# A change to a kernel

A Trainium2 kernel in raw Bass. Each change is traced through the code before it is run; then its result is given, and at the end why.

## The inputs

The reference program's inputs, by name, type and shape:

~~~text
x: float32 [4, 512, 256]
ctx_1024: float32 [4, 512, 256]
g_xattn: float32 [2]
g_ffn: float32 [2]
L0_xattn_W_q: float32 [256, 256]
L0_xattn_W_k: float32 [256, 256]
L0_xattn_W_v: float32 [256, 256]
L0_xattn_W_o: float32 [256, 256]
L0_ffn_scores: float32 [1024, 8]
L0_ffn_expert_weights: float32 [1024, 2]
L0_ffn_expert_indices: int32 [1024, 2]
L0_ffn_w1: float32 [8, 256, 1024]
L0_ffn_w2: float32 [8, 1024, 256]
L0_ffn_bias: float32 [256]
L1_xattn_Wq: float32 [256, 256]
L1_xattn_bq: float32 [256]
L1_xattn_Wk: float32 [256, 256]
L1_xattn_bk: float32 [256]
L1_xattn_Wv: float32 [256, 256]
L1_xattn_bv: float32 [256]
L1_xattn_Wo: float32 [256, 256]
L1_xattn_bo: float32 [256]
L1_ffn_w_gate: float32 [768, 256]
L1_ffn_w_up: float32 [768, 256]
L1_ffn_w_down: float32 [256, 768]
~~~

## The kernel

This version passes the check below. Parts that the changes do not touch are left out, as marked.

~~~python
from contextlib import ExitStack
import numpy as np
# ... lines 3 to 8 stand in the diff
U16 = mybir.dt.uint16
U32 = mybir.dt.uint32
ALU = mybir.AluOpType
ACT = mybir.ActivationFunctionType
AX = mybir.AxisListType
P = 128
D = 256
KC = D // P
B, S = 4, 512
NT = B * S // P
TB = S // P
H, DK = 16, 16
G = 4
NG = H // G
# ... lines 23 to 28 left out
QF = 768
QC = QF // P
# ... lines 31 to 33 left out
ROWS = 6 * DK
RUNS = [(0, 3), (3, 2), (5, 1)]
MAGIC = 1.5 * 2.0 ** 23
ROOT_BITS = float(0x5f3759df)
QMAX = 32767.0
TINY = 1e-12
# ... lines 40 to 48 stand in the diff
        def sb(name, shape, dt=F32):
            return ctx.enter_context(nc.sbuf_tensor(name, shape, dt))
# ... lines 51 to 64 stand in the diff
        ones = sb("ones", [P, P])
        gates = sb("gates", [P, 4])
        tg = sb("tg", [P, 4])
        bias_row = sb("bias_row", [P, D])
# ... lines 69 to 77 left out
        MX = sb("MX", [P, 2, TB, G])
        MP = sb("MP", [P, TB, PARTS, G], BF16)
        MD = sb("MD", [P, TB, G])
        MR = sb("MR", [PARTS * G, 2, S], BF16)
        rden = sb("rden", [P, TB, G])
# ... lines 83 to 92 left out
        before = sb("before", [P, ROUTED, E])
# ... lines 94 to 102 left out
        cm = sb("cm", [P, 2])
        cmx = sb("cmx", [P, 64])
        table = sb("table", [P, 1])
        gcol = sb("gcol", [P, 2])
        gcol_int = sb("gcol_int", [P, 2], I16)
        gcol_steps = sb("gcol_steps", [P, 2], U16)
        ws = sb("ws", [P, 3, 3, QC * D // BLOCK])
# ... lines 110 to 112 left out
        ones_tile = sb("ones_tile", [P, PARTS * H * S // P], BF16)
        W1 = BIG[:, 0:E * KC * FF]
        W2 = BIG[:, E * KC * FF:2 * E * KC * FF]
        QS = BIG[:, 28672:32768].bitcast(BF16).rearrange("p (g h t) -> p g h t", g=NG, h=G)
        KS = KSt[:, :].rearrange("p (g h t) -> p g h t", g=NG, h=G)
        OALL = BIG[:, 24576:28672].rearrange("p (i n) -> p i n", i=NT)
        at = 0
        CT = BIG[:, at:at + 4096].rearrange("p (c t) -> p c t", c=KC); at += 4096
        XNT = BIG[:, at:at + 1024].rearrange("p (c t) -> p c t", c=KC); at += 1024
        PT = BIG[:, at:at + 3072].bitcast(BF16).rearrange("p (j r t) -> p j r t", j=4, r=PARTS); at += 3072
        VBS = BIG[:, at:at + B * TB * H * (DK + 1)].rearrange("p (b t h d) -> p b t h d", b=B, t=TB, h=H); at += B * TB * H * (DK + 1)
        VB_ONES = VBS.rearrange("p b t h d -> p (b t h) d")[:, :, DK:DK + 1]
        RB = BIG[:, at:at + 1024].rearrange("p (j t) -> p j t", j=2); at += 1024
        AW = BIG[:, at:at + 1536].rearrange("p (c n) -> p c n", c=3 * KC); at += 1536
        assert at <= E * KC * FF
        assert E * KC * FF <= 24576 - 3 * QC * D
# ... lines 129 to 135 stand in the diff
        ones_dram = nc.dram_tensor("ones_rows_kept", (PARTS, NG, G, S), BF16).ap()
        xs_dram = nc.dram_tensor("slot_rows", ((SLOT_TILES + 1) * P, D), F32).ap()
        ys_dram = nc.dram_tensor("slot_results", ((SLOT_TILES + 1) * P, D), F32).ap()
        x_in = [sem(f"x_in{b}") for b in range(B)]
# ... lines 140 to 155 left out
        dve_link = sem("dve_link")
# ... lines 157 to 224 left out
        qwt_ready = sem("qwt_ready")
        col_max = sem("col_max")
        max_spread = sem("max_spread")
        nx_ready = sem("nx_ready")
        nx_turned = sem("nx_turned")
        nxt_ready = sem("nxt_ready")
# ... lines 231 to 236 stand in the diff
        qw_step = sem("qw_step")
        up_int = sem("up_int")
        sig_round = sem("sig_round")
        gate_scaled = sem("gate_scaled")
        o_scaled = sem("o_scaled")
        sig_done = sem("sig_done")
        prod_done = sem("prod_done")
# ... lines 244 to 247 left out
        def moe_buffers():
            return dict(
# ... lines 250 to 252 left out
                w1=Pt[:, :].rearrange("p (q c n) -> p q c n", q=2, c=KC),
                ht=[OT[:, :, :].rearrange("p q t -> p (q t)").rearrange("p (c n) -> p c n", c=FC),
                    VS[:, :, :, :, :].rearrange("p g t h d -> p (g t h d)")[:, 0:FF].rearrange("p (c n) -> p c n", c=FC)],
                got=BIG[:, 24576:28672].rearrange("p (k i n) -> p k i n", k=TOPK, i=ROUTED),
            )
# ... lines 258 to 270 stand in the diff
            w = Q["raw"][:, k * QC * D:(k + 1) * QC * D]
            return w, w.rearrange("p (b n) -> p b n", n=BLOCK), QC * D // BLOCK
        M = moe_buffers()
        Q = quant_buffers()
        def bank(i, k=1):
            return PS[:, i:i + k, :].rearrange("p a b -> p (a b)")
        ST = [bank(0, 2), bank(2, 2)]
        PV = bank(6)
        RING = [bank(4), bank(5), bank(7)]
# ... lines 280 to 300 left out
        def qk_bank(c):
            return bank(2 + c)
        def value_rows(p):
            return VBS[:, p]
        def context(layer, p):
            b = ORDER[layer][p]
            return CT[:, :, b * S:(b + 1) * S]
        def weight(layer, which):
            return AW[:, which * KC:(which + 1) * KC, :]
        def normed(layer, p):
            return XN[:, TB * ORDER[layer][p]:TB * ORDER[layer][p] + TB, :]
        linked = [0]
        def link(eng, ins):
            linked[0] += 1
            ins.then_inc(dve_link, 1)
            eng.wait_ge(dve_link, linked[0])
        def wait(eng, s, value):
            if not isinstance(value, int) or value > 0:
                eng.wait_ge(s, value)
# ... lines 320 to 324 left out
        def over_tiles(eng, body, last=3):
# ... lines 326 to 328 left out
            for t in range(SLOT_TILES - last, SLOT_TILES):
                body(t // 2, t % 2, t)
        assert SLOT_TILES % 2 == 1
        def piece(ap, i):
# ... lines 333 to 342 stand in the diff
            return halves(Q["sig"][:, i % SIGS, :]) if i else gcol[:, 1:2]
# ... lines 344 to 352 stand in the diff
            return PS[:, 2 * (j % 2):2 * (j % 2) + 2, :]
        assert QC % 2 == 0 and PIECES == BANKS // 2
        W0_AT = 2 * TB + 2
        W2_AT = BANKS * 3 // 4
        PAIRS_SOON = 3
        def pairs_at(i):
# ... lines 359 to 364 stand in the diff
        FFN_A, FFN_B = range(0, 10), range(10, NT)
        FFN_PARTS = {"ffn_a": FFN_A, "ffn_b": FFN_B}
        ACT_B = range(13, NT)
        def x_tiles(some):
            return [x_tile(1, i) for i in some]
        def x_tile(layer, i):
            return TB * ORDER[layer][i // TB] + i % TB
# ... lines 372 to 387 left out
        def load_context(eng, layer, p):
            b = ORDER[layer][p]
# ... lines 390 to 397 left out
        def _(sp):
            def store_part(layer, kind, p, c):
# ... lines 400 to 402 left out
                for half in range(2):
                    sp.dma_start(qk_dram[layer, which, p, 2 * c + half].rearrange("r p t -> p r t"),
                                 PT[half * G * DK:(half + 1) * G * DK, j, :, :]).then_inc(part_out[j], 16)
# ... lines 406 to 511 left out
            def load_v(layer, b, g):
                sp.dma_start(VS[:, g], v_dram[layer, b, :, :, G * g:G * g + G, :]).then_inc(v_stack[g], 16)
# ... lines 514 to 530 left out
            def load_x(b):
                sp.dma_start(X[:, TB * b:TB * b + TB, :], io["x"][b]).then_inc(x_in[b], 16)
# ... lines 533 to 542 left out
            sp.dma_start(WO[:, :, :], io["attn_w"][0, 3]).then_inc(wo_in, 16)
# ... lines 544 to 564 left out
            sp.dma_start(WO[:, :, :], io["attn_w"][1, 3]).then_inc(wo_in, 16)
# ... lines 566 to 589 left out
            for i in range(NT):
                sp.wait_ge(y_final, i + 1)
                sp.dma_start(out[i // TB, (i % TB) * P:(i % TB + 1) * P, :], X[:, i, :]).then_inc(stored, 16)
            sp.wait_ge(stored, 16 * NT)
        @block.gpsimd
        def _(gp):
# ... lines 596 to 599 left out
            gp.memset(magic[:, 0:1], MAGIC).then_inc(gp_consts, 1)
            gp.memset(magic[:, 1:2], -MAGIC).then_inc(gp_consts, 1)
# ... lines 602 to 617 left out
            def low_part(layer, kind, p, c):
                gp.wait_ge(mid_done, made(layer, kind, p, c) + 1)
                gp.tensor_tensor(part_of(kind, p, c, 2), RB[:, c, :], part_of(kind, p, c, 1), ALU.subtract).then_inc(lo_done, 1)
# ... lines 621 to 657 left out
            def split_max(n, g):
# ... lines 659 to 661 left out
                wait(gp, max_turned, s)
                gp.tensor_tensor(MP[:, :, 0, :], MX[:, q, :, :], zero, ALU.subtract).then_inc(max_link, 1)
                gp.wait_ge(max_link, 3 * s + 1)
                gp.tensor_tensor(MD[:, :, :], MX[:, q, :, :], MP[:, :, 0, :], ALU.subtract).then_inc(max_link, 1)
                gp.wait_ge(max_link, 3 * s + 2)
                gp.tensor_tensor(MP[:, :, 1, :], MD[:, :, :], zero, ALU.subtract).then_inc(max_link, 1)
                gp.wait_ge(max_link, 3 * s + 3)
                gp.tensor_tensor(MP[:, :, 2, :], MD[:, :, :], MP[:, :, 1, :], ALU.subtract).then_inc(max_parts, 1)
            def route_tiles():
                steps = 0
                gp.wait_ge(ranks_taken, 1)
                gp.memset(before[:, 0, :], 0.0).then_inc(tile_sums, 1)
                for i in range(1, ROUTED):
                    steps += 1
                    gp.wait_ge(tile_sums, steps)
                    gp.tensor_tensor(before[:, i, :], before[:, i - 1, :], totals[:, i - 1, :], ALU.add).then_inc(tile_sums, 1)
                gp.wait_ge(tile_sums, ROUTED)
                gp.tensor_tensor(rt[0][:, :], before[:, ROUTED - 1, :], totals[:, ROUTED - 1, :], ALU.add).then_inc(tile_sums, 1)
                gp.wait_ge(tile_sums, ROUTED + 1)
                gp.tensor_scalar(rt[1][:, :], rt[0][:, :], 1.0 / P, (P - 1) / (2.0 * P), ALU.mult, ALU.add).then_inc(tile_sums, 1)
                gp.wait_ge(tile_sums, ROUTED + 2)
                gp.tensor_scalar(rt[1][:, :], rt[1][:, :], MAGIC, 1.0, ALU.add, ALU.mult).then_inc(tile_sums, 1)
                gp.wait_ge(tile_sums, ROUTED + 3)
                gp.tensor_scalar(rt[1][:, :], rt[1][:, :], -MAGIC, 1.0, ALU.add, ALU.mult).then_inc(tile_sums, 1)
            def route_upto():
                gp.wait_ge(tile_sums, ROUTED + 4)
                gp.tensor_copy(upto[:, 0:1], rt[1][:, 0:1]).then_inc(tile_sums, 1)
                for e in range(1, E):
                    gp.wait_ge(tile_sums, ROUTED + 4 + e)
                    gp.tensor_tensor(upto[:, e:e + 1], upto[:, e - 1:e], rt[1][:, e:e + 1], ALU.add).then_inc(tile_sums, 1)
# ... lines 692 to 701 left out
            def load_experts(n, g, first, last):
                if last:
                    load_w2(gp, g, w2_in)
                elif not first:
                    load_w1(NG * (n - 1) + g)
                elif g == 0:
                    route_tiles()
                elif g == 3:
                    route_upto()
                elif g == 2:
# ... lines 712 to 715 left out
                elif g == 1:
# ... lines 717 to 730 left out
            for i in range(NT):
                if i == 0:
                    gp.wait_ge(x_upd, NT)
                gp.tensor_tensor(X[:, i, :], X[:, i, :], bias_row[:, :], ALU.add).then_inc(biased, 1)
# ... lines 735 to 737 left out
            gp.wait_ge(tg_bias, 3)
            gp.wait_ge(xn_ready, NORMS_BEFORE_FFN)
            def add_bias(n, g, first, last):
                for i in range(TB * g, TB * g + TB) if first else ():
# ... lines 742 to 748 stand in the diff
                scale = ws[:, k, 1, 0:nb].unsqueeze(2).to_broadcast([P, nb, BLOCK])
                gp.tensor_tensor(wb, wb, factor, ALU.mult).then_inc(qw_step, 1)
                for first, op0, second, op1 in ((MAGIC, ALU.add, 1.0, ALU.mult),
                                                (MAGIC + 7.0, ALU.min, MAGIC - 8.0, ALU.max),
                                                (-MAGIC, ALU.add, 1.0, ALU.mult)):
                    steps += 1
                    gp.wait_ge(qw_step, steps)
                    gp.tensor_scalar(w, w, first, second, op0, op1).then_inc(qw_step, 1)
# ... lines 757 to 762 stand in the diff
            load_weight(act, 0, 2, awv_in)
            load_context(act, 0, 1)
            load_weight(act, 0, 0, awq_in)
            load_context(act, 0, 2)
# ... lines 767 to 773 left out
            def high_part(layer, kind, p, c):
                act.wait_ge(qk_done, made(layer, kind, p, c) + 1)
                wait(act, part_out[slot(kind, p, c)], landed(layer, kind, p))
# ... lines 777 to 779 left out
                else:
                    act.activation(part_of(kind, p, c, 0), qk_bank(c), ACT.Copy).then_inc(hi_done, 1)
            def middle_part(layer, kind, p, c):
                act.wait_ge(r_done, made(layer, kind, p, c) + 1)
                act.activation(part_of(kind, p, c, 1), RB[:, c, :], ACT.Copy).then_inc(mid_done, 1)
# ... lines 785 to 789 left out
            def copy_xnt(layer, p, c):
# ... lines 791 to 793 left out
                act.activation(XNT[:, c, :], bank(c), ACT.Copy).then_inc(xnt_evac, 1)
            def write_back(b):
                act.wait_ge(back_shift, 1)
                for i in range(TB * b, TB * b + TB):
                    act.activation(XN[:, i, :], X[:, i, :], ACT.Identity, scale=rstd[:, i:i + 1],
                                   bias=shift[:, i:i + 1]).then_inc(xn_ready, 1)
            def take_half(layer, p, half):
                act.wait_ge(v_done, 2 * (B * layer + p) + half + 1)
                act.activation(value_rows(p)[:, 2 * half:2 * half + 2, :, 0:DK].rearrange("p t h d -> p (t h) d"),
                               bank(6).rearrange("p (t d) -> p t d", d=DK), ACT.Copy).then_inc(v_taken, 1)
# ... lines 804 to 915 left out
            def copy_out(s, q):
                act.wait_ge(pv_done, 4 * (s + 1))
                wait(act, ot_turned, s - 1)
                act.activation(OT[:, q, :], PV, ACT.Copy).then_inc(ot_ready, 1)
            def copy_max(n, g, turned):
                act.wait_ge(max_turned, NG * n + g + 1)
                wait(act, max_rows[(g + 2) % NG], 16 * (n + g // 2))
                act.activation(MR[:, g % 2, :], turned[0:PARTS * G, 0:S // 2].bitcast(BF16),
                               ACT.Copy).then_inc(max_copied, 1)
# ... lines 925 to 927 left out
            def attention(layer):
                def batch(n, first, last):
                    for g in range(NG):
                        s = NG * n + g
                        for kc in range(TB):
                            u = 4 * s + kc
                            for half in range(2):
                                act.wait_ge(st_done, 2 * u + half + 1)
                                wait(act, pv_done, u - 1)
                                act.activation(PP[:, 2 * (kc % 2) + half, :, :].rearrange("p h t -> p (h t)"),
                                               ST[half], ACT.Exp, scale=DK ** -0.5).then_inc(exp_done, 1)
# ... lines 939 to 942 left out
                                load_max_rows(n + (g + 1) // NG, (g + 1) % NG)
                            if last and g >= 2:
                                copy_turned(layer, TB * (g - 2) + kc, 4)
                over_batches(act, layer, batch)
# ... lines 947 to 954 stand in the diff
                wait(act, out_done, t - 1)
                act.activation(TT[:, i % 2, :], bank(source)[:, 0:D], ACT.Copy).then_inc(on_evac, 1)
            def write_norm(some):
                for i in some:
                    t = x_tile(1, i)
                    act.activation(XF[:, t, :], X[:, t, :], ACT.Identity, scale=rstd[:, i:i + 1],
# ... lines 961 to 974 left out
            def expert_tile(m, q, t):
# ... lines 976 to 978 left out
                act.activation(M["ys"][:, q, :], bank(4 + q)[:, 0:D], ACT.Copy).then_inc(ys_ready, 1)
            def gelu(m, q, ahead, t):
                nq = (q + ahead) % 2
                for half in range(2):
                    act.wait_ge(h_done, 2 * (2 * m + q + ahead) + half + 1)
                    act.activation(M["ht"][nq][:, 4 * half:4 * half + 4, :].rearrange("p c n -> p (c n)"),
                                   bank(2 * nq + half), ACT.Gelu).then_inc(gelu_done, 1)
# ... lines 986 to 998 left out
            def copy_nx(p):
                b = ORDER[1][p]
                for c in range(KC):
                    act.wait_ge(nx_turned, KC * p + c + 1)
                    act.activation(Q["xt"][:, c, b * S:(b + 1) * S], bank(p % 2 * 2 + c), ACT.Copy).then_inc(nxt_ready, 1)
# ... lines 1004 to 1013 left out
            for p in range(B):
                b = ORDER[1][p]
                for c in range(KC):
# ... lines 1017 to 1046 stand in the diff
                    wait(act, sig_round, i - SIGS)
                    act.activation(sig_piece(i - 1), whole_piece(i - 1), ACT.Sigmoid,
                                   scale=sc[:, S_G:S_G + 1]).then_inc(sig_done, 1)
                for j in pairs_at(i):
# ... lines 1051 to 1058 stand in the diff
            for i in range(NT):
                act.activation(tokens(i), tokens(i), ACT.Identity, scale=sc[:, F_O:F_O + 1],
                               bias=magic[:, 0:1]).then_inc(o_scaled, 1)
        @block.vector
        def _(dve):
            def route_slots():
# ... lines 1065 to 1069 left out
                dve.tensor_tensor(slots[:, :, :], hot[:, :, 0, :], hot[:, :, 1, :], ALU.add).then_inc(onehots, 1)
# ... lines 1071 to 1075 left out
            def route_places():
                dve.wait_ge(tile_sums, ROUTED + 4 + E)
                link(dve, dve.tensor_tensor(rt[2][:, :], upto[:, :], rt[1][:, :], ALU.subtract))
                link(dve, dve.tensor_scalar(rt[3][:, :], rt[2][:, :], float(P), None, ALU.mult))
                link(dve, dve.tensor_tensor(place[:, :, :], place[:, :, :], before[:, :, :], ALU.add))
                link(dve, dve.tensor_tensor(place[:, :, :], place[:, :, :],
                                            rt[3][:, :].unsqueeze(1).to_broadcast([P, ROUTED, E]), ALU.add))
                for k in range(TOPK):
                    link(dve, dve.tensor_tensor(picked[:, :, :], place[:, :, :], hot[:, :, k, :], ALU.mult))
                    link(dve, dve.tensor_reduce(posf[:, k, :], picked[:, :, :], AX.X, ALU.add))
                    if k == 0:
                        link(dve, dve.tensor_tensor(place[:, :, :], place[:, :, :], hot[:, :, 0, :], ALU.add))
                dve.tensor_copy(pos_i[:, :, :], posf[:, :, :]).then_inc(placed, 1)
            def route_experts():
                dve.tensor_copy(tile_f[:, :], tile_no[:, :])
                link(dve, dve.memset(ex[0][:, :], 0.0))
                for e in range(E):
                    link(dve, dve.scalar_tensor_tensor(ex[(e + 1) % 2][:, :], tile_f[0:1, :], upto[0:1, e:e + 1],
                                                       ex[e % 2][:, :], ALU.is_ge, ALU.add))
# ... lines 1095 to 1106 left out
            def norm_var(name):
# ... lines 1108 to 1111 left out
                dve.tensor_scalar(ve[:, cols], mv[:, cols, 1], EPS, None, ALU.add).then_inc(ln_var, 1)
# ... lines 1113 to 1132 left out
            def moe_writes(name):
                for i in NORM_TILES[name]:
                    dve.tensor_scalar(XN_MOE[:, i, :], X[:, i, :], mv[:, i, 0:1], rstd[:, i:i + 1],
                                      ALU.subtract, ALU.mult).then_inc(xn_ready, 1)
# ... lines 1137 to 1144 left out
            def norm_shift(name):
                cols = norm_cols(name)
                dve.scalar_tensor_tensor(shift[:, cols], mv[:, cols, 0], -1.0, rstd[:, cols],
                                         ALU.mult, ALU.mult).then_inc(ln_rstd, 1)
# ... lines 1149 to 1151 left out
            def rest_of(layer, kind, p, c):
                at = made(layer, kind, p, c)
                dve.wait_ge(hi_done, at + 1)
                wait(dve, lo_done, at - 1)
                if layer:
                    dve.scalar_tensor_tensor(RB[:, c, :], qk_bank(c), bias_of(kind, c),
                                             part_of(kind, p, c, 0), ALU.add, ALU.subtract).then_inc(r_done, 1)
                else:
                    dve.tensor_tensor(RB[:, c, :], qk_bank(c), part_of(kind, p, c, 0),
                                      ALU.subtract).then_inc(r_done, 1)
# ... lines 1162 to 1164 left out
            def low_part(layer, kind, p, c):
                dve.wait_ge(mid_done, made(layer, kind, p, c) + 1)
                dve.tensor_tensor(part_of(kind, p, c, 2), RB[:, c, :], part_of(kind, p, c, 1),
                                  ALU.subtract).then_inc(lo_done, 1)
# ... lines 1169 to 1171 left out
            def back_root():
                root_norm("back")
                dve.scalar_tensor_tensor(shift[:, 0:ROUTED], mv[:, 0:ROUTED, 0], -1.0, rstd[:, 0:ROUTED],
                                         ALU.mult, ALU.mult).then_inc(back_shift, 1)
            def add_value_bias():
                dve.wait_ge(value_bias, 1)
                dve.scalar_tensor_tensor(bias_row[:, :], RING[0][:, 0:D], tg[:, 1:2], bias_row[:, :],
                                         ALU.mult, ALU.add).then_inc(tg_bias, 1)
            def norm_writes(name, layer, p, tiles):
                for i in tiles:
                    dve.tensor_scalar(normed(layer, p + (i - tiles[0]) // TB)[:, (i - tiles[0]) % TB, :], X[:, i, :],
                                      mv[:, i, 0:1], rstd[:, i:i + 1], ALU.subtract, ALU.mult).then_inc(xn_ready, 1)
# ... lines 1184 to 1278 left out
            def maxima(n, g, some):
                wait(dve, max_parts, NG * n + g - 1)
# ... lines 1281 to 1284 left out
            def normalise(s, n, g, turned):
                dve.wait_ge(ot_turned, s + 1)
                o = turned.rearrange("p (t h d) -> p t h d", t=TB, h=G)
                dve.reciprocal(rden[:, :, :], o[:, :, :, DK]).then_inc(rden_ready, 1)
                dve.wait_ge(rden_ready, s + 1)
                to = BIG[:, bass.ds(24576 + n * (TB * D), TB * D)].rearrange("p (t n) -> p t n", t=TB)
                dve.tensor_tensor(to[:, :, g * G * DK:(g + 1) * G * DK].rearrange("p t (h d) -> p t h d", h=G),
                                  o[:, :, :, 0:DK], rden[:, :, :].unsqueeze(3).to_broadcast([P, TB, G, DK]),
                                  ALU.mult).then_inc(o_ready, 1)
# ... lines 1294 to 1355 left out
            def update(layer, i, source):
# ... lines 1357 to 1360 left out
                dve.scalar_tensor_tensor(X[:, tile, :], bank(source)[:, 0:D], tg[:, layer:layer + 1], X[:, tile, :],
                                         ALU.mult, ALU.add).then_inc(x_upd, 1)
# ... lines 1363 to 1368 left out
            def stage_w1(m, q, ahead):
                t = 2 * m + q + ahead
                p = (q + ahead) % 2
                wait(dve, h_done, 2 * t - 2)
# ... lines 1373 to 1381 left out
            dve.tensor_scalar(bias_row[:, :], bias_row[:, :], tg[:, 2:3], None, ALU.mult).then_inc(tg_bias, 1)
            tail(0)
            def slots_turned(m, q, ahead):
                dve.wait_ge(xs_turned, 2 * m + q + ahead + 1)
                dve.tensor_copy(M["xst"][:, (q + ahead) % 2, :],
                                bank(6 + (q + ahead) % 2)[:, 0:D]).then_inc(xst_ready, 1)
# ... lines 1388 to 1390 left out
            def expert_tile(m, q, t):
# ... lines 1392 to 1399 left out
                elif t == SLOT_TILES - 5:
                    dve.wait_ge(ab_in, AB_IN)
                    dve.tensor_scalar(bias_row[:, :], TGBO[:, :], tg[:, 1:2], None, ALU.mult).then_inc(tg_bias, 1)
# ... lines 1403 to 1407 left out
            def combine(i):
# ... lines 1409 to 1411 left out
                dve.scalar_tensor_tensor(X[:, i, :], y1, ewt[:, i, 1:2], X[:, i, :],
                                         ALU.mult, ALU.add).then_inc(combined, 1)
            prep_second()
            attention(1)
            def col_abs_max(column, first, count):
                return dve.tensor_reduce(cmx[:, column:column + 1],
                                         XF[:, first:first + count, :].rearrange("p i n -> p (i n)"), AX.X, ALU.max,
                                         apply_absolute_value=True)
# ... lines 1420 to 1450 left out
            for i in range(FFN_B[0], ACT_B[0]):
                norm_write(XF, x_tile(1, i), i).then_inc(xf_dve, 1)
# ... lines 1453 to 1458 left out
            dve.tensor_reduce(cm[:, 0:1], cmx[:, 0:4], AX.X, ALU.max).then_inc(col_max, 1)
            spread_max(0, 7)
            link(dve, dve.tensor_scalar(sc[:, S_X:S_X + 1], sc[:, A_MAX:A_MAX + 1], 1.0 / QMAX, TINY, ALU.mult, ALU.max))
            dve.reciprocal(sc[:, F_X:F_X + 1], sc[:, S_X:S_X + 1]).then_inc(scales, 1)
            for p in range(B):
# ... lines 1464 to 1497 stand in the diff
                return dve.tensor_reduce(cmx[:, j:j + 1], src, AX.XY, ALU.max, apply_absolute_value=True)
            def product(i):
                dve.wait_ge(sig_round, i + 1)
                if i == 0:
                    last = dve.scalar_tensor_tensor(cmx[:, 32:33], steps_piece(0), 1.0 / SIG_STEPS, whole_piece(0),
                                                    ALU.mult, ALU.mult)
                else:
                    last = dve.tensor_tensor_reduce(gate_piece(i), steps_piece(i), whole_piece(i), -1.0 / SIG_STEPS, 0.0,
                                                    ALU.mult, ALU.max, cmx[:, 32 + i:33 + i])
                return last.then_inc(prod_done, 1)
            for i in range(PIECES + 1):
                dve.wait_ge(sig_done, i + 1)
                dve.tensor_scalar(steps_piece(i), sig_piece(i), SIG_STEPS, None, ALU.mult).then_inc(sig_round, 1)
# ... lines 1511 to 1513 left out
            dve.wait_ge(prod_done, PIECES + 1)
            dve.tensor_reduce(cm[:, 0:1], cmx[:, 32:33 + PIECES], AX.X, ALU.max).then_inc(col_max, 1)
            link(dve, pair_max(PIECES - 1))
            dve.tensor_reduce(cm[:, 1:2], cmx[:, 0:PIECES], AX.X, ALU.max).then_inc(col_max, 1)
            spread_max(2, 7)
            next_scale(0, sc[:, S_G:S_G + 1], S_2, F_2).then_inc(scales, 1)
            spread_max(3, 6)
            next_scale(0, sc[:, S_X:S_X + 1], S_U, F_U).then_inc(scales, 1)
            for i in range(PIECES + 1):
                if i < PIECES:
# ... lines 1524 to 1530 stand in the diff
                                             apply_absolute_value=True)
            link(dve, last)
            dve.tensor_reduce(cm[:, 0:1], cmx[:, 0:PIECES], AX.X, ALU.max).then_inc(col_max, 1)
            link(dve, dve.tensor_tensor(sc[:, UNIT:UNIT + 1], sc[:, S_2:S_2 + 1], sc[:, S_U:S_U + 1], ALU.mult))
            spread_max(4, 7)
            next_scale(0, sc[:, UNIT:UNIT + 1], S_O, F_O).then_inc(scales, 1)
            link(dve, dve.scalar_tensor_tensor(sc[:, OUT_F:OUT_F + 1], sc[:, S_O:S_O + 1], -1.0, tg[:, 3:4],
                                               ALU.mult, ALU.mult))
            for i in range(NT + 4):
                if i < NT:
                    dve.wait_ge(o_scaled, i + 1)
                    dve.tensor_scalar(tokens(i), tokens(i), MAGIC, None, ALU.subtract).then_inc(o_int, 1)
                if i >= 4:
                    j = i - 4
                    dve.wait_ge(dn_done, j + 1)
                    dve.scalar_tensor_tensor(X[:, j, :], bank(j % 4)[:, 0:D], sc[:, OUT_F:OUT_F + 1], X[:, j, :],
                                             ALU.mult, ALU.add).then_inc(y_final, 1)
        @block.tensor
        def _(pe):
            def keep_busy(count, to):
                for _ in range(count):
                    pe.matmul(to, ones[:, :], ones[:, :], start=True, stop=True)
# ... lines 1553 to 1560 left out
            def value_bias_out():
# ... lines 1562 to 1564 left out
                for c in range(KC):
                    last = pe.matmul(RING[0][:, 0:D], BQK[:, 2 * KC + c:2 * KC + c + 1].to_broadcast([P, P]), WO[:, c, :],
                                     start=(c == 0), stop=(c == KC - 1))
                last.then_inc(value_bias, 1)
            def prep_first():
                pe.wait_ge(awk_in, 16)
                pe.wait_ge(ct_in[ORDER[0][0]], CONTEXT_IN[0])
# ... lines 1572 to 1577 left out
                pe.wait_ge(ct_in[ORDER[0][1]], 16)
# ... lines 1579 to 1594 left out
                pe.wait_ge(ct_in[ORDER[0][2]], 16)
# ... lines 1596 to 1617 left out
                pe.wait_ge(ct_in[ORDER[0][3]], 16)
# ... lines 1619 to 1658 left out
            def prep_second():
# ... lines 1660 to 1662 left out
                pe.wait_ge(ct_in[ORDER[1][0]], CONTEXT_IN[ORDER[1][0]] + 16)
# ... lines 1664 to 1670 left out
                pe.wait_ge(ct_in[ORDER[1][1]], CONTEXT_IN[ORDER[1][1]] + 16)
# ... lines 1672 to 1685 left out
                pe.wait_ge(ct_in[ORDER[1][2]], CONTEXT_IN[ORDER[1][2]] + 16)
# ... lines 1687 to 1698 left out
                pe.wait_ge(ct_in[ORDER[1][3]], CONTEXT_IN[ORDER[1][3]] + 16)
# ... lines 1700 to 1743 left out
            def turn_x(layer, p, c):
# ... lines 1745 to 1750 left out
                wait(pe, xnt_evac, KC * (n - 1) + c + 1 if n else 0)
# ... lines 1752 to 1755 left out
            def key_step(layer, p, c, kc):
                if kc == 0:
                    wait(pe, r_done, made(layer, "k", p, c) - 1)
# ... lines 1759 to 1781 left out
            def value_steps(layer, p, some):
                n = B * layer + p
                for t in some:
                    if t % 2 == 0:
                        wait(pe, v_taken, 2 * n + t // 2)
# ... lines 1787 to 1794 left out
            def max_scores(n, g, some, max_before=None, out_before=None):
                for i in some:
# ... lines 1797 to 1803 left out
                    else:
                        wait(pe, max_taken, 16 * (NG * n + g) + ring_before(i))
# ... lines 1806 to 1816 left out
            def key_scores(s, n, g, kc, half):
                if kc == 0 and half == 0:
                    pe.wait_ge(max_rows[g], 16 * (n + 1))
                wait(pe, exp_done, 2 * (4 * s + kc) + half - 1)
# ... lines 1821 to 1825 left out
            def values(s, n, g, kc):
                pe.wait_ge(exp_done, 2 * (4 * s + kc) + 2)
                if kc == 0:
                    pe.wait_ge(v_stack[g], 16 * (n + 1))
                    wait(pe, ot_ready, s)
# ... lines 1831 to 1884 left out
            def turn_weight(k, a, to):
                if a == 0:
                    pe.wait_ge(qw_ready, k + 1)
                if k == 0:
                    pe.wait_ge(o_ready, 2 * NG * B)
                    wait(pe, qwt_ready, a - 1)
                else:
                    pe.wait_ge(x_upd, 2 * NT)
                    pe.wait_ge(qwt_ready, 3 * k)
# ... lines 1894 to 1945 left out
            def turn_slots(m, q, ahead):
                p = (q + ahead) % 2
                pe.wait_ge(xs_in[p], 16 * (m + (q + ahead) // 2 + 1))
                wait(pe, xst_ready, 2 * m + q + ahead - 1)
# ... lines 1950 to 1952 left out
            def hidden(m, q, ahead):
# ... lines 1954 to 1957 left out
                for half in range(2):
                    wait(pe, gelu_done, 2 * t + half - 3)
# ... lines 1960 to 1965 left out
            def expert_tile(m, q, t):
# ... lines 1967 to 1973 left out
                wait(pe, ys_ready, n - 1)
                for c in range(FC):
                    last = pe.matmul(bank(4 + q)[:, 0:D], M["ht"][q][:, c, :],
# ... lines 1977 to 1979 left out
            keep_busy(14, bank(0)[:, 0:P])
# ... lines 1981 to 1996 left out
            def turn_nx(p, act_ones, dve_ones):
                pe.wait_ge(xf_act, act_ones)
                wait(pe, xf_dve, dve_ones)
                for c in range(KC):
                    wait(pe, nxt_ready, KC * (p - 2) + c + 1 if p > 1 else 0)
                    for t in range(TB):
                        last = pe.transpose(bank(p % 2 * 2 + c)[:, t * P:(t + 1) * P],
                                            XF[:, TB * ORDER[1][p] + t, c * P:(c + 1) * P], identf[:, :])
# ... lines 2005 to 2011 left out
            def spread_max(r, column, to):
                pe.wait_ge(col_max, r + 1)
                pe.matmul(bank(to)[:, 0:P], cm[:, column:column + 1].to_broadcast([P, P]), identf[:, :],
                          start=True, stop=True).then_inc(max_spread, 1)
            spread_max(0, 0, 7)
# ... lines 2017 to 2038 stand in the diff
                        turn_weight(2, a, 4 + a)
                if k == BANKS:
                    spread_max(1, 0, 7)
            spread_max(2, 0, 7)
            spread_max(3, 1, 6)
            pe.wait_ge(prod_done, 2 * PIECES - 2)
            keep_busy(20, bank(5)[:, 0:P])
            spread_max(4, 0, 7)
            keep_busy(8, bank(5)[:, 0:P])
            pe.wait_ge(qwt_ready, 9)
            for i in range(NT):
                pe.wait_ge(o_int, i + 1)
# ... lines 2051 to 2058 stand in the diff
          "w_gate", "w_up", "w_down")
def layout(inputs):
    a = {k: np.ascontiguousarray(v) for k, v in inputs.items()}
    def by_step(w):
        return np.ascontiguousarray(w.reshape(w.shape[:-1] + (NG, G, DK)).swapaxes(-1, -2)).reshape(w.shape)
# ... lines 2064 to 2087 left out
def kernel(**inputs):
# ... lines 2089 to 2094 left out
    out = nc.dram_tensor("out_x", (B, S, D), F32, kind="ExternalOutput").ap()
# ... lines 2096 to 2098 left out
~~~

## The check

Each version is built for the chip and then run in the instruction-level simulator with its race detector on. The run must end, and the outputs must be finite and agree with the reference within bounds. A version can fail by a data race, a semaphore race, a deadlock, NaN or inf, wrong values, a read of memory that it has not written, or a refusal by the build. The simulator fills memory that was never written with NaN and refuses most reads of bytes that still belong to an earlier tile. The race detector takes semaphore waits and drains, with what follows from them, as order. Queue order serves between TensorE's matmuls and transposes, except in the row-tile case below; on another engine it does not order a compute instruction's write after an earlier compute instruction's read, whatever the distance. It also counts as data races, when nothing orders them, two engines on one PSUM bank and 32-partition quadrant, reads included; two matmuls from different row tiles of one tiling mode into one bank and quadrant; and two Pool instructions in which different Q7 cores both read or both write the same 16 partitions, the cores being counted from each operand's start partition. A wait on an engine's compute instruction covers its earlier compute instructions. Most reads of SBUF or PSUM bytes last written under another tensor's name are refused, padding included.

## Change 1, to the kernel above

~~~diff
--- before.py
+++ after.py
@@ -3,6 +3,7 @@
 import concourse.bass as bass
 from concourse import mybir
 F32 = mybir.dt.float32
+F32R = mybir.dt.float32r
 BF16 = mybir.dt.bfloat16
 I32 = mybir.dt.int32
 I16 = mybir.dt.int16
@@ -40,9 +41,10 @@
 A_MAX, S_X, F_X, S_U, F_U, S_G, F_G, S_2, F_2, S_O, F_O, OUT_F, UNIT, T0, T1 = (0, *range(2, 16))
 PIECES = QC * 2
 BANKS = QC * B
-SIGS = 4
+SIGS = 2
+WHOLES = 4
 SIG_STEPS = 65536.0
-STEPS = 3
+STEPS = 2
 UPS = 8
 def build_program(nc, io, out):
     with ExitStack() as ctx:
@@ -51,14 +53,17 @@
         def sem(name):
             return ctx.enter_context(nc.semaphore(name))
         PS = ctx.enter_context(nc.psum_tensor("PS", [P, 8, 512], F32))
-        BIG = sb("BIG", [P, 32768])
-        KSt = sb("KSt", [P, 4 * G * S], BF16)
-        Pt = sb("Pt", [P, 4096])
+        with nc.sbuf_tensor("BIG", [P, 32768], F32) as BIG, nc.sbuf_tensor("KSt", [P, 4 * G * S], BF16) as KSt, \
+                nc.sbuf_tensor("Pt", [P, 4096], F32) as Pt, nc.sbuf_tensor("VS", [P, NG, TB, G, DK + 1], F32) as VS, \
+                nc.sbuf_tensor("OT", [P, 2, S], F32) as OT, nc.sbuf_tensor("TT", [P, 2, D], F32) as TT, \
+                nc.sbuf_tensor("WO", [P, KC, D], F32) as WO:
+            pass
+        WG = sb("WG", [P, 2, 2, KC, QF], F32R)
+        sb("over_weights", [P, 32768 - 4 * KC * QF])
+        XH = sb("XH", [P, KC, B * S], F32R)
+        XL = sb("XL", [P, KC, B * S], F32R)
+        late = sb("late", [P, QC * D + 1024 * SIGS])
         X = sb("X", [P, NT, D])
-        VS = sb("VS", [P, NG, TB, G, DK + 1])
-        OT = sb("OT", [P, 2, S])
-        TT = sb("TT", [P, 2, D])
-        WO = sb("WO", [P, KC, D])
         identf = sb("identf", [P, P])
         identb = sb("identb", [P, P], BF16)
         upper = sb("upper", [P, P])
@@ -129,7 +134,7 @@
         k32 = KSt[:, :].bitcast(F32)
         XN = Pt[:, :].rearrange("p (i n) -> p i n", i=NT)
         XN_MOE = k32[:, 0:ROUTED * D].rearrange("p (i n) -> p i n", i=ROUTED)
-        XF = BIG[:, 3 * QC * D:3 * QC * D + NT * D].rearrange("p (i n) -> p i n", i=NT)
+        XF = BIG[:, 6144:6144 + NT * D].rearrange("p (i n) -> p i n", i=NT)
         PP = Pt[:, :].rearrange("p (q h t) -> p q h t", q=4, h=2)
         qk_dram = nc.dram_tensor("qk_parts", (2, 2, B, NG, PARTS, G * DK, S), BF16).ap()
         v_dram = nc.dram_tensor("v_rows", (2, B, P, TB, H, DK + 1), F32).ap()
@@ -231,6 +236,11 @@
         ug_done = sem("ug_done")
         ug_copied = sem("ug_copied")
         up_copied = sem("up_copied")
+        qw_split = sem("qw_split")
+        split_step = sem("split_step")
+        x_low = sem("x_low")
+        x_low_late = sem("x_low_late")
+        x_whole = sem("x_whole")
         scales = sem("scales")
         q_magic = sem("q_magic")
         w_scales = sem("w_scales")
@@ -258,13 +268,13 @@
         def quant_buffers():
             return dict(
                 raw=BIG[:, 24576 - 3 * QC * D:24576],
-                wt=BIG[:, 0:3 * QC * D],
-                up=BIG[:, 16896:29184].rearrange("p (c t) -> p c t", c=QC),
-                gate=BIG[:, 4608:16896].rearrange("p (c t) -> p c t", c=QC),
-                xt=KSt[:, :].bitcast(F32).rearrange("p (c t) -> p c t", c=KC),
-                sig=Pt[:, :].rearrange("p (q n) -> p q n", q=SIGS),
-                whole=BIG[:, 29184:29184 + 512 * SIGS].bitcast(I16).rearrange("p (q n) -> p q n", q=SIGS),
-                steps=BIG[:, 31232:31232 + 512 * STEPS].bitcast(U16).rearrange("p (q n) -> p q n", q=STEPS),
+                wt=[BIG[:, 28672:28672 + QC * D], BIG[:, 30208:30208 + QC * D], late[:, 0:QC * D]],
+                up=BIG[:, 18432:18432 + 1024 * (PIECES - 1)].rearrange("p (q n) -> p q n", q=PIECES - 1),
+                gate=BIG[:, 6144:18432].rearrange("p (c t) -> p c t", c=QC),
+                xt=BIG[:, 24576:28672].rearrange("p (c t) -> p c t", c=KC),
+                sig=late[:, QC * D:QC * D + 1024 * SIGS].rearrange("p (q n) -> p q n", q=SIGS),
+                whole=BIG[:, 29696:29696 + 512 * WHOLES].bitcast(I16).rearrange("p (q n) -> p q n", q=WHOLES),
+                steps=BIG[:, 31744:31744 + 512 * STEPS].bitcast(U16).rearrange("p (q n) -> p q n", q=STEPS),
                 ups=KSt[:, :].bitcast(I16).rearrange("p (q n) -> p q n", q=UPS),
             )
         def quant_weight(k):
@@ -333,10 +343,6 @@
             p, c = divmod(2 * i, QC)
             b = ORDER[1][p]
             return ap[:, c:c + 2, b * S:(b + 1) * S]
-        def ug_place(k):
-            p, c = divmod(k, QC)
-            b = ORDER[1][p]
-            return Q["gate"][:, c, b * S:(b + 1) * S]
         def gate_piece(i):
             return piece(Q["gate"], i - 1) if i else gcol[:, 0:1]
         def sig_piece(i):
@@ -344,9 +350,11 @@
         def halves(ap):
             return ap.rearrange("p (a n) -> p a n", a=2)
         def whole_piece(i):
-            return halves(Q["whole"][:, i % SIGS, :]) if i else gcol_int[:, 0:1]
+            return halves(Q["whole"][:, i % WHOLES, :]) if i else gcol_int[:, 0:1]
         def steps_piece(i):
             return halves(Q["steps"][:, i % STEPS, :]) if i else gcol_steps[:, 0:1]
+        def up_piece(i):
+            return halves(Q["up"][:, i, :])
         def ups_piece(i):
             return halves(Q["ups"][:, i % UPS, :])
         def pair_banks(j):
@@ -359,6 +367,12 @@
             if i <= PAIRS_SOON:
                 return range(i - 1, i) if i > 0 else ()
             return range(i - 2, i - 1) if PAIRS_SOON + 1 < i <= PIECES else ()
+        GATE_PARTS = PIECES + 1
+        def gate_part(t):
+            if t < PIECES - 1:
+                return piece(Q["gate"], t), pair_banks(t), 2 * t + 2
+            half = t - PIECES + 1
+            return piece(Q["gate"], PIECES - 1)[:, half:half + 1, :], pair_banks(PIECES - 1)[:, half:half + 1, :], BANKS - 1 + half
         def tokens(i):
             return Q["gate"][:, :, i * P:(i + 1) * P]
         ORDER = [[0, 1, 2, 3], [2, 3, 0, 1]]
@@ -742,7 +756,8 @@
                     gp.tensor_tensor(X[:, i, :], X[:, i, :], bias_row[:, :], ALU.add).then_inc(biased, 1)
             attention(1, add_bias)
             steps = 0
-            for k in range(3):
+            def quantise(k):
+                nonlocal steps
                 gp.wait_ge(w_scales, k + 1)
                 w, wb, nb = quant_weight(k)
                 factor = ws[:, k, 2, 0:nb].unsqueeze(2).to_broadcast([P, nb, BLOCK])
@@ -757,6 +772,28 @@
                 steps += 1
                 gp.wait_ge(qw_step, steps)
                 gp.tensor_tensor(wb, wb, scale, ALU.mult).then_inc(qw_ready, 1)
+            def split_weight(k):
+                high, low = [WG[:, r, k, :, :].rearrange("p c n -> p (c n)") for r in range(2)]
+                gp.wait_ge(qwt_ready, 3 * k + 3)
+                gp.tensor_scalar(high, Q["wt"][k], 1.0, 1.0, ALU.mult, ALU.mult).then_inc(split_step, 1)
+                gp.wait_ge(split_step, k + 1)
+                gp.tensor_tensor(low, Q["wt"][k], high.bitcast(F32), ALU.subtract).then_inc(qw_split, 1)
+            def split_x(p):
+                b = ORDER[1][p]
+                for c in range(KC):
+                    ap = Q["xt"][:, c, b * S:(b + 1) * S]
+                    gp.wait_ge(nx_ready, KC * p + c + 1)
+                    gp.tensor_scalar(ap, ap, -MAGIC, 1.0, ALU.add, ALU.mult).then_inc(x_whole, 1)
+                    gp.wait_ge(x_whole, KC * (p - 1) + c + 1)
+                    gp.tensor_tensor(XL[:, c, b * S:(b + 1) * S], ap, XH[:, c, b * S:(b + 1) * S].bitcast(F32),
+                                     ALU.subtract).then_inc(x_low_late, 1)
+            quantise(0)
+            quantise(1)
+            split_weight(0)
+            for p in range(1, B):
+                split_x(p)
+            quantise(2)
+            split_weight(1)
         @block.scalar
         def _(act):
             load_first_context(act, 0)
@@ -947,8 +984,7 @@
                 copy_out(NG * B * (layer + 1) - 1, 1)
             def copy_weight(k, a, source):
                 act.wait_ge(qwt_turned, 3 * k + a + 1)
-                act.activation(Q["wt"][:, k * QC * D + a * 512:k * QC * D + a * 512 + 512], bank(source),
-                               ACT.Copy).then_inc(qwt_ready, 1)
+                act.activation(Q["wt"][k][:, a * 512:a * 512 + 512], bank(source), ACT.Copy).then_inc(qwt_ready, 1)
             def copy_turned(layer, i, source):
                 t = NT * layer + i
                 act.wait_ge(tro_done, t + 1)
@@ -1017,30 +1053,31 @@
                     ap = Q["xt"][:, c, b * S:(b + 1) * S]
                     act.activation(ap, ap, ACT.Identity, scale=sc[:, F_X:F_X + 1],
                                    bias=magic[:, 0:1]).then_inc(q_magic, 1)
-            def copy_banks(some):
-                for k in some:
-                    act.wait_ge(ug_done, k + 1)
-                    act.activation(ug_place(k), bank(k % 4), ACT.Copy).then_inc(ug_copied, 1)
-            copy_banks(range(4))
+            def copy_gates(some):
+                for t in some:
+                    to, source, made_by = gate_part(t)
+                    act.wait_ge(ug_done, made_by)
+                    act.activation(to, source, ACT.Copy).then_inc(ug_copied, 1)
+            copy_gates(range(2))
             for a in range(3):
                 copy_weight(1, a, 4 + a)
             act.activation(table[:, :], magic[:, 0:1], ACT.Sigmoid)
-            copy_banks(range(4, W2_AT))
+            copy_gates(range(2, W2_AT // 2))
             for a in range(3):
                 copy_weight(2, a, 4 + a)
-            copy_banks(range(W2_AT, BANKS))
+            copy_gates(range(W2_AT // 2, GATE_PARTS))
             def copy_pair(j):
                 act.wait_ge(ug_done, BANKS + 2 * j + 2)
-                act.activation(piece(Q["up"], j), pair_banks(j), ACT.Copy).then_inc(up_copied, 1)
+                act.activation(up_piece(j), pair_banks(j), ACT.Copy).then_inc(up_copied, 1)
             def scale_up(i):
                 act.wait_ge(scales, 4)
                 wait(act, prod_done, PIECES + 1 + i - UPS + 1 if i >= UPS else 0)
-                act.activation(ups_piece(i), piece(Q["up"], i) if i < PIECES - 1 else pair_banks(i), ACT.Copy,
+                act.activation(ups_piece(i), up_piece(i) if i < PIECES - 1 else pair_banks(i), ACT.Copy,
                                scale=sc[:, F_U:F_U + 1]).then_inc(up_int, 1)
             act.wait_ge(scales, 2)
             for i in range(PIECES + 2):
                 if i <= PIECES:
-                    wait(act, prod_done, i - SIGS + 1)
+                    wait(act, prod_done, i - WHOLES + 1)
                     act.activation(whole_piece(i), gate_piece(i), ACT.Copy, scale=sc[:, F_G:F_G + 1]).then_inc(gate_int, 1)
                 if i > 0:
                     act.wait_ge(gate_int, i)
@@ -1051,8 +1088,8 @@
                     copy_pair(j)
             act.wait_ge(scales, 3)
             for i in range(PIECES):
-                wait(act, prod_done, PIECES + 1 + i - SIGS + 1 if i >= SIGS else 0)
-                act.activation(whole_piece(i + SIGS), piece(Q["gate"], i), ACT.Copy,
+                wait(act, prod_done, PIECES + 1 + i - WHOLES + 1 if i >= WHOLES else 0)
+                act.activation(whole_piece(i + WHOLES), piece(Q["gate"], i), ACT.Copy,
                                scale=sc[:, F_2:F_2 + 1]).then_inc(gate_scaled, 1)
                 scale_up(i)
             act.wait_ge(scales, 5)
@@ -1464,34 +1501,37 @@
                 b = ORDER[1][p]
                 for c in range(KC):
                     dve.wait_ge(q_magic, KC * p + c + 1)
-                    ap = Q["xt"][:, c, b * S:(b + 1) * S]
-                    dve.tensor_scalar(ap, ap, MAGIC, None, ALU.subtract).then_inc(nx_ready, 1)
+                    ap, high = Q["xt"][:, c, b * S:(b + 1) * S], XH[:, c, b * S:(b + 1) * S]
+                    dve.tensor_scalar(high, ap, MAGIC, None, ALU.subtract).then_inc(nx_ready, 1)
+                    if p == 0:
+                        dve.wait_ge(nx_ready, c + 1)
+                        dve.scalar_tensor_tensor(XL[:, c, b * S:(b + 1) * S], ap, MAGIC, high.bitcast(F32),
+                                                 ALU.subtract, ALU.subtract).then_inc(x_low, 1)
             weight_scales(2)
-            def bank_max(k):
-                dve.wait_ge(ug_copied, k + 1)
-                return dve.tensor_reduce(cmx[:, k:k + 1], ug_place(k),
-                                         AX.X, ALU.max, apply_absolute_value=True)
+            def gate_max(t):
+                return dve.tensor_reduce(cmx[:, t:t + 1], gate_part(t)[0], AX.XY, ALU.max, apply_absolute_value=True)
             def next_scale(col, unit, s_, f_):
                 link(dve, dve.tensor_tensor(sc[:, T0:T0 + 1], sc[:, A_MAX + col:A_MAX + col + 1], unit, ALU.mult))
                 link(dve, dve.tensor_scalar(sc[:, s_:s_ + 1], sc[:, T0:T0 + 1], 1.0 / QMAX, TINY, ALU.mult, ALU.max))
                 link(dve, dve.reciprocal(sc[:, T1:T1 + 1], sc[:, s_:s_ + 1]))
                 return dve.tensor_tensor(sc[:, f_:f_ + 1], sc[:, T1:T1 + 1], unit, ALU.mult)
-            def bank_top(k):
-                return dve.tensor_reduce(cmx[:, BANKS + k:BANKS + k + 1], ug_place(k), AX.X, ALU.max)
-            for k in range(BANKS):
-                last = bank_max(k)
-                if k < BANKS - 1:
-                    bank_top(k)
+            def gate_top(t):
+                return dve.tensor_reduce(cmx[:, GATE_PARTS + t:GATE_PARTS + t + 1], gate_part(t)[0], AX.XY, ALU.max)
+            for t in range(GATE_PARTS):
+                dve.wait_ge(ug_copied, t + 1)
+                last = gate_max(t)
+                if t < GATE_PARTS - 1:
+                    gate_top(t)
             link(dve, last)
-            dve.tensor_reduce(cm[:, 0:1], cmx[:, 0:BANKS], AX.X, ALU.max).then_inc(col_max, 1)
-            link(dve, bank_top(BANKS - 1))
-            dve.tensor_reduce(gcol[:, 0:1], cmx[:, BANKS:2 * BANKS], AX.X, ALU.max)
+            dve.tensor_reduce(cm[:, 0:1], cmx[:, 0:GATE_PARTS], AX.X, ALU.max).then_inc(col_max, 1)
+            link(dve, gate_top(GATE_PARTS - 1))
+            dve.tensor_reduce(gcol[:, 0:1], cmx[:, GATE_PARTS:2 * GATE_PARTS], AX.X, ALU.max)
             spread_max(1, 7)
             next_scale(0, sc[:, S_X:S_X + 1], S_G, F_G).then_inc(scales, 1)
             def pair_max(j):
                 if j < PIECES - 1:
                     dve.wait_ge(up_copied, j + 1)
-                    src = piece(Q["up"], j)
+                    src = up_piece(j)
                 else:
                     dve.wait_ge(ug_done, 2 * BANKS)
                     src = pair_banks(j)
@@ -1524,7 +1564,7 @@
                     ap = piece(Q["gate"], i)
                     dve.wait_ge(gate_scaled, i + 1)
                     dve.wait_ge(up_int, i + 1)
-                    dve.tensor_tensor(ap, whole_piece(i + SIGS), ups_piece(i), ALU.mult).then_inc(prod_done, 1)
+                    dve.tensor_tensor(ap, whole_piece(i + WHOLES), ups_piece(i), ALU.mult).then_inc(prod_done, 1)
                 if i > 0:
                     dve.wait_ge(prod_done, PIECES + 1 + i)
                     last = dve.tensor_reduce(cmx[:, i - 1:i], piece(Q["gate"], i - 1), AX.XY, ALU.max,
@@ -2017,22 +2057,32 @@
             for a in range(3):
                 turn_weight(1, a, 4 + a)
             pe.wait_ge(nxt_ready, KC * B)
-            wt = Q["wt"]
             for k in range(2 * BANKS):
                 c, p, w = k % QC, k // QC % B, k // BANKS
                 b = ORDER[1][p]
-                if 4 <= k < BANKS + 4:
-                    pe.wait_ge(ug_copied, k - 3)
-                elif k >= 4 and k % 2 == 0:
-                    pe.wait_ge(up_copied, (k - BANKS) // 2 - 1)
-                if k == BANKS:
-                    pe.wait_ge(qwt_ready, 6)
+                if k >= 4 and k % 2 == 0:
+                    if k < BANKS + 2:
+                        pe.wait_ge(ug_copied, k // 2 - 1)
+                    elif k == BANKS + 2:
+                        pe.wait_ge(ug_copied, GATE_PARTS)
+                    else:
+                        pe.wait_ge(up_copied, (k - BANKS) // 2 - 1)
+                if k % BANKS == 0:
+                    pe.wait_ge(qw_split, w + 1)
                 for kc in range(KC):
                     if k < BANKS and c == 0:
                         pe.wait_ge(nx_ready, KC * p + kc + 1)
-                    at = w * QC * D + kc * QF + c * P
-                    last = pe.matmul(bank(k % 4), wt[:, at:at + P], Q["xt"][:, kc, b * S:(b + 1) * S],
-                                     start=(kc == 0), stop=(kc == KC - 1))
+                    for r in range(2):
+                        pe.matmul(bank(k % 4), WG[:, r, w, kc, c * P:(c + 1) * P], XH[:, kc, b * S:(b + 1) * S],
+                                  start=(kc == 0 and r == 0), stop=False)
+                for kc in range(KC):
+                    if k < BANKS and c == 0:
+                        if p == 0:
+                            pe.wait_ge(x_low, kc + 1)
+                        else:
+                            pe.wait_ge(x_low_late, KC * (p - 1) + kc + 1)
+                    last = pe.matmul(bank(k % 4), WG[:, 0, w, kc, c * P:(c + 1) * P], XL[:, kc, b * S:(b + 1) * S],
+                                     start=False, stop=(kc == KC - 1))
                 last.then_inc(ug_done, 1)
                 if k == W2_AT - 1:
                     for a in range(3):
@@ -2051,8 +2101,7 @@
                 if i >= 4:
                     pe.wait_ge(y_final, i - 3)
                 for c in range(QC):
-                    at = 2 * QC * D + c * D
-                    last = pe.matmul(bank(i % 4)[:, 0:D], Q["gate"][:, c, i * P:(i + 1) * P], wt[:, at:at + D],
+                    last = pe.matmul(bank(i % 4)[:, 0:D], Q["gate"][:, c, i * P:(i + 1) * P], Q["wt"][2][:, c * D:(c + 1) * D],
                                      start=(c == 0), stop=(c == QC - 1))
                 last.then_inc(dn_done, 1)
 _NAMES = ("x", "ctx_t", "gates", "attn_w", "attn_bqk", "attn_bvo", "expert_indices", "expert_weights", "moe_bias", "w1", "w2",
~~~

### Trace

1. Hunks in order.
- Constants: `F32R`; `SIGS` 4→2, `WHOLES = 4`, `STEPS` 3→2.
- Allocation: BIG, KSt, Pt, VS, OT, TT, WO are opened and closed; WG, over_weights, XH, XL, late are opened on those bytes.
- XF moves to BIG 6144.
- Five semaphores: `qw_split`, `split_step`, `x_low`, `x_low_late`, `x_whole`.
- `quant_buffers`: wt, up, gate, xt, sig, whole, steps all move. `up_piece` and `gate_part` (13 parts) are new.
- Pool: `quantise`, `split_weight`, `split_x`.
- Scalar: `copy_weight` target, `copy_gates`, ring waits on `WHOLES`.
- Vector: XH and XL writes, 13 gate maxima.
- TensorE: three F32R products per kc, new waits, and wt[2] for the down product.

2. Overlay bytes. BIG is 131072, KSt 16384, Pt 16384, VS 4352, OT 4096, TT 2048, WO 2048; the sum is 176384. WG is 24576 and over_weights 106496, together exactly BIG. XH is 16384 on KSt and XL is 16384 on Pt. late is 3584*4 = 14336 against 12544 for VS..WO, so growth is 1792 bytes and X comes after it. The layout relies on closed tensors giving back their space in order, which the context-manager form implies.

3. BIG map in words: WG 0..6144, gate 6144..18432, up 18432 + 11*1024 = 29696, whole 29696..31744, steps 31744..32768. Raw is 19968..24576, xt 24576..28672, wt[0] 28672..30208, wt[1] 30208..31744. Among the overlaps are up[1..5] on raw, up[6..9] on xt, up[10] on wt[0], whole on wt[0] and wt[1], and wt[0], wt[1] and steps on QS (28672..32768).

4. wt[0] on QS: can Scalar write while key scores still read? `turn_weight(0)` waits `o_ready, 2 * NG * B`, all 32 steps of both layers, and `copy_weight` waits `qwt_turned`. The key reads are finished. WG on CT/XNT/PT: `split_weight(0)` waits `qwt_ready` 3, downstream of the same wait, so layer-1 attention has ended and the earlier part stores had to land for its loads.

5. xt on OALL. `copy_nx(0)` has b = 2 and writes words 25600..26112 and 27648..28160, OALL tiles 4, 5, 12, 13. It waits `nx_turned` from the transposes of `turn_nx`. The calls of tail and `turn_nx` are left out; `turn_nx` is defined after the block that would hold the tail, and on TensorE `nx_turned` covers earlier transposes. Nothing printed contradicts this.

6. up on raw and xt. up[1] needs `ug_done` 28; raw 2 was turned after k = 17. up[6] needs `ug_done` 38; by k = 18 TensorE had waited `x_low_late` 6 and, at p = 0, `x_low` 2, so the Pool and Vector reads of xt are done. up[10] needs 46, after `qw_split` 1. These close by transitivity.

7. whole on wt[1]: does Pool's `split_weight(1)` still read it? Scalar waits `scales` 2, which follows `spread_max(1, 0, 7)`, issued after k = 24. That product waited `qw_split, w + 1` = 2. Closed.

8. Names. XH bytes are read as XH after `nx_ready`. The ups ring reuses KSt after `scales` 4, which follows the whole product loop; Scalar writes each slot as KSt before Vector reads it. XL covers Pt, and sig has left Pt. late 0..1536 is written by `copy_weight(2)` and read after `qwt_ready` 9; sig is written before each read. The VS, OT, TT, WO readers come before `x_upd` 2*NT. No foreign-name read appears.

9. Pool order and cycles. Pool runs q0, q1, s0, x1..x3, q2, s1. `split_weight(0)` waits `qwt_ready` 3. `split_x(1)` waits `nx_ready` 3, which needs only `q_magic`. q2 needs `w_scales` 3, from `weight_scales(2)` after the Vector loop. TensorE at k = 17 needs `qw_ready` 3, after x3, and `qwt_ready` 6. The latter comes from Scalar after `copy_gates(range(2))`, which needs `ug_done` 4. Scalar's `copy_gates(range(2, 9))` ends at `made_by` 18, the product just done. k = 24 needs `qw_split` 2, from `qwt_ready` 6. No cycle.

10. split_x. In-place `ap` waits `nx_ready` KC*p+c+1, so Vector's read is done. p=1,c=0 waits `x_whole` 1; p=3,c=1 waits 6. XL p = 0 is written by Vector after `nx_ready` c+1, with MAGIC still in ap and subtracted there. Every operand starts at partition 0, so each Q7 core keeps to its own partitions.

11. PSUM ring. k = 4 waits `ug_copied` 1 (t=0, banks 0 and 1). k = 22 waits 10 (t=9: k=18,19, banks 2 and 3). k = 24 waits 11 (k=20,21). k = 26 waits 13, which covers t=11 and 12 (`made_by` 23, 24). k = 28 waits `up_copied` 1; k = 46 waits 10 (pair 9, banks 2 and 3). Odd k follows its pair. Only the first product of a bank has start, the later ones add, and stop comes last; the Trainium skill's page on PSUM makes start clear that bank's bits, and each bank holds one group at a time.

12. Values. high is rounded to F32R, low is the remainder, and the sum is Wh*Xh + Wl*Xh + Wh*Xl; only Wl*Xl is dropped. X is an integer up to 32767. All matmul operands are F32R and are written under F32R outputs. Moving width is 512, one bank. The exact rounding of F32R is something the Trainium skill does not say; any split near half the mantissa serves.

13. Rings. whole(i) waits `prod_done` i-3, so product(i-4) is done. sig(i-1) waits `sig_round` i-2, so the reader of sig(i-3) is done. steps is now 2: steps(i) overwrites the slot that product(i-2) read on the same engine. Is that ordered? Scalar's chain gives only `prod_done` i-2, i.e. product(i-3), which is not enough alone. Lines 1511-1513 are left out, but `prod_done, PIECES + 1` follows at once, and pair maxima 0..10 must also fit there, so product(i) most plausibly stands in the same trip. Then product(i-1) waits `sig_round` i, the completion of steps(i-1), which covers the earlier product(i-2). Closed on that placement; a product delayed by one trip would race.

14. Second pass: `whole_piece(i + WHOLES)` is slot i%4; i = 4 waits 14, product 0 of that pass. cmx columns: maxima 0..12, tops 13..25, products 32..44. Pair maxima rewrite 0..11 after `link(dve, gate_top(...))` covers the cm reduce. `gate_part(11)` is [P,1,512] on both sides, and AX.XY still reduces it.

15. Weighing. No certain fault was found. The riskiest access is the two-slot steps ring, closed by `dve.wait_ge(sig_round, i + 1)` in `product`; next come xt on OALL, closed by `nx_turned`, and F32R acceptance by the build. The forecast is a pass, with a data race as the main alternative.

Verdict before the run: it passes the check (chance of passing: 77 in 100).

### Result

The version passed the check. It also gave the right result on a Trainium2 chip.

## Why change 1 passed

A near version failed with a data race:

~~~text
PsumBankConflict: PSUM bank conflict (core 0): Activation READ(PS) and the earlier DVE READ(PS) both use PSUM bank 2, partitions 0-31, and nothing orders them: the earlier instruction is DVE instruction #1051 and engine Activation is only synchronized with DVE instructions through #1027.
Prior Instruction I-5514 : DVE TensorReduce out=[dt.float32@cmx_set+11:[[64, 128], [1, 1]]] in=[dt.float32@PS_set+1024:[[4096, 128], [512, 2], [1, 512]]] op=AluOpType.max axis=AxisListType.XY apply_absolute_value=True  update:S[dve_link]++1
[cut]
~~~

From that version to this one (the hunks that bear on the fault; one other is left out):

~~~diff
--- before.py
+++ after.py
@@ -368,4 +368,10 @@
                 return range(i - 1, i) if i > 0 else ()
             return range(i - 2, i - 1) if PAIRS_SOON + 1 < i <= PIECES else ()
+        GATE_PARTS = PIECES + 1
+        def gate_part(t):
+            if t < PIECES - 1:
+                return piece(Q["gate"], t), pair_banks(t), 2 * t + 2
+            half = t - PIECES + 1
+            return piece(Q["gate"], PIECES - 1)[:, half:half + 1, :], pair_banks(PIECES - 1)[:, half:half + 1, :], BANKS - 1 + half
         def tokens(i):
             return Q["gate"][:, :, i * P:(i + 1) * P]
@@ -1049,7 +1055,8 @@
                                    bias=magic[:, 0:1]).then_inc(q_magic, 1)
             def copy_gates(some):
-                for j in some:
-                    act.wait_ge(ug_done, 2 * j + 2)
-                    act.activation(piece(Q["gate"], j), pair_banks(j), ACT.Copy).then_inc(ug_copied, 1)
+                for t in some:
+                    to, source, made_by = gate_part(t)
+                    act.wait_ge(ug_done, made_by)
+                    act.activation(to, source, ACT.Copy).then_inc(ug_copied, 1)
             copy_gates(range(2))
             for a in range(3):
@@ -1502,8 +1509,6 @@
                                                  ALU.subtract, ALU.subtract).then_inc(x_low, 1)
             weight_scales(2)
-            def gate_source(j):
-                return piece(Q["gate"], j) if j < PIECES - 1 else pair_banks(j)
-            def gate_max(j):
-                return dve.tensor_reduce(cmx[:, j:j + 1], gate_source(j), AX.XY, ALU.max, apply_absolute_value=True)
+            def gate_max(t):
+                return dve.tensor_reduce(cmx[:, t:t + 1], gate_part(t)[0], AX.XY, ALU.max, apply_absolute_value=True)
             def next_scale(col, unit, s_, f_):
                 link(dve, dve.tensor_tensor(sc[:, T0:T0 + 1], sc[:, A_MAX + col:A_MAX + col + 1], unit, ALU.mult))
@@ -1511,16 +1516,15 @@
                 link(dve, dve.reciprocal(sc[:, T1:T1 + 1], sc[:, s_:s_ + 1]))
                 return dve.tensor_tensor(sc[:, f_:f_ + 1], sc[:, T1:T1 + 1], unit, ALU.mult)
-            def gate_top(j):
-                dve.tensor_reduce(cmx[:, PIECES + j:PIECES + j + 1], gate_source(j), AX.XY, ALU.max)
-            for j in range(PIECES):
-                if j < PIECES - 1:
-                    dve.wait_ge(ug_copied, j + 1)
-                else:
-                    dve.wait_ge(ug_done, BANKS)
-                gate_top(j)
-                last = gate_max(j)
+            def gate_top(t):
+                return dve.tensor_reduce(cmx[:, GATE_PARTS + t:GATE_PARTS + t + 1], gate_part(t)[0], AX.XY, ALU.max)
+            for t in range(GATE_PARTS):
+                dve.wait_ge(ug_copied, t + 1)
+                last = gate_max(t)
+                if t < GATE_PARTS - 1:
+                    gate_top(t)
             link(dve, last)
-            dve.tensor_reduce(cm[:, 0:1], cmx[:, 0:PIECES], AX.X, ALU.max).then_inc(col_max, 1)
-            dve.tensor_reduce(gcol[:, 0:1], cmx[:, PIECES:2 * PIECES], AX.X, ALU.max)
+            dve.tensor_reduce(cm[:, 0:1], cmx[:, 0:GATE_PARTS], AX.X, ALU.max).then_inc(col_max, 1)
+            link(dve, gate_top(GATE_PARTS - 1))
+            dve.tensor_reduce(gcol[:, 0:1], cmx[:, GATE_PARTS:2 * GATE_PARTS], AX.X, ALU.max)
             spread_max(1, 7)
             next_scale(0, sc[:, S_X:S_X + 1], S_G, F_G).then_inc(scales, 1)
@@ -2058,10 +2062,10 @@
                 b = ORDER[1][p]
                 if k >= 4 and k % 2 == 0:
-                    if k < BANKS + 4:
+                    if k < BANKS + 2:
                         pe.wait_ge(ug_copied, k // 2 - 1)
+                    elif k == BANKS + 2:
+                        pe.wait_ge(ug_copied, GATE_PARTS)
                     else:
                         pe.wait_ge(up_copied, (k - BANKS) // 2 - 1)
-                    if k == BANKS + 2:
-                        pe.wait_ge(col_max, 2)
                 if k % BANKS == 0:
                     pe.wait_ge(qw_split, w + 1)
~~~

The easiest place to break is the last gate pair, t = 11 and 12, made in PSUM banks 2 and 3. In the near version Vector took `gate_source(11)`, which is `pair_banks(11)`, after `dve.wait_ge(ug_done, BANKS)`. Scalar copied the same banks after `act.wait_ge(ug_done, 2 * j + 2)`, also 24. Both waits name TensorE and neither orders the two readers. The message shows a Vector reduce with output `cmx_set+11`, reading two 512-word banks from `PS_set+1024`, against a Scalar read; the Scalar instruction is cut, so that it is the `copy_gates` copy of pair 11 is likely.

The rule is in the message, in the stated check and in the Trainium skill's PSUM page: two engines may not use one bank and quadrant unordered, reads included.

Here `gate_max` and `gate_top` read `gate_part(t)[0]`, the SBUF gate, after `dve.wait_ge(ug_copied, t + 1)`. Scalar alone reads the gate banks. TensorE refills banks 2 and 3 at k = 26 after `ug_copied` 13, so the old `col_max` wait is no longer needed.

Vector still reads PSUM in `pair_max(11)`. Scalar's `scale_up(11)` reads the same banks only after `scales` 4, which follows that reduce through `link`, `col_max` and the scale chain.

The trace in hindsight. The forecast was right. Step 11 came closest: its counts recompute, and `ug_copied` 13 before k = 26 is the true refill guard. It treated only TensorE against Scalar, though; no step asked whether Vector and Scalar read one bank together, for the gate maxima or for `pair_max(11)` against `scale_up(11)`.

Step 12 is false in "All matmul operands are F32R": the down product takes `Q["gate"]` and `Q["wt"][2]`, both F32.

Step 5 rested on left-out calls and step 13 on the left-out placement of `product`; step 2 assumed how closed tensors give space back. The pass settles these for the simulator, and the build's acceptance of F32R. The separate chip run gave the right result.

To carry over. When maxima or copies of a PSUM result are moved between engines, check every pair of readers of a bank as well as writer against reader: two waits on the same TensorE count do not order the two readers.
